# A change to a kernel

A Trainium2 kernel in raw Bass. Each change is traced through the code before it is run; then its result is given, and at the end why.

## The inputs

The reference program's inputs, by name, type and shape:

~~~text
x: float32 [6250, 256]
src: int32 [206250]
dst: int32 [206250]
edge_weight: float32 [206250]
L0_gnn_epsilon: float32 [1, 1]
L0_gnn_w1: float32 [512, 256]
L0_gnn_b1: float32 [512]
L0_gnn_g1: float32 [512]
L0_gnn_beta1: float32 [512]
L0_gnn_w2: float32 [256, 512]
L0_gnn_b2: float32 [256]
L0_gnn_g2: float32 [256]
L0_gnn_beta2: float32 [256]
L0_ffn_Wr: float32 [256, 8]
L0_ffn_br: float32 [8]
L0_ffn_ln_g: float32 [8, 256]
L0_ffn_ln_b: float32 [8, 256]
L0_ffn_W1: float32 [8, 256, 1024]
L0_ffn_b1: float32 [8, 1024]
L0_ffn_W2: float32 [8, 1024, 256]
L0_ffn_b2: float32 [8, 256]
~~~

## The kernel

This version passes the check below. Parts that the changes do not touch are left out, as marked.

~~~python
from contextlib import ExitStack
import concourse.bass as bass
from concourse import mybir
P = 128
F32 = mybir.dt.float32
I32 = mybir.dt.int32
ALU = mybir.AluOpType
ACT = mybir.ActivationFunctionType
AX_X = mybir.AxisListType.X
DVE = mybir.EngineType.DVE
LN_EPS = 1e-5
RING = 16
FREED = 4
SPAN = 2 * RING
SELS = 8
SUMS = 4
GROUP = 7
ROUTED = 2
HOTS = 4
class Chain:
    def __init__(self, eng, sem):
        self.eng, self.sem, self.n, self.before = eng, sem, 0, 0
    def __call__(self, ins):
        self.n += 1
        ins.then_inc(self.sem, 1)
        self.eng.wait_ge(self.sem, self.before + self.n)
    def enter(self, i, per):
        self.before = i * per
def interleave(node_work, sum_step, steps, share):
    ahead = next(node_work)
    for n in range(steps):
        sum_step(n)
        ahead -= share
        while ahead <= 0:
            ahead += next(node_work, 2 * SPAN)
    for _ in node_work:
        pass
def gnn_moe(nc, x, src_rows, dst_rows, weight_rows, src_cols, dst_cols, next_dst_cols, weight_cols, epsilon,
            w1t, w2t, gnn_rows, g1t, beta1t, wr, br, ln_gt, ln_bt, expert_w1, expert_w2,
            expert_b1t, expert_b2, consts, out):
    NODES, D = x.shape
    NT = NODES // P
    NG = NT // GROUP
    ET = src_rows.shape[0]
    STEPS = ET + NT - 1
    PASSES = STEPS // RING
    BORDER_PASSES = (NT - 1) // RING
    SPANS = ET // SPAN
    REST_PASSES = (ET - SPANS * SPAN) // RING
    TAIL_TILES = 3
    HID = w1t.shape[1]
    DC, HC = D // P, HID // P
    E, _, FF = expert_w1.shape
    FC = FF // P
    SLOT_TILES = (ROUTED * NODES + E * (P - 1)) // P
    BOUND = 512
    assert ET % RING == 0 and STEPS % (2 * SPAN) == 0 and (NT - 1) % RING == 0 and NG * GROUP == NT and D == 256 and FF == 1024
    x_scratch = nc.dram_tensor("normed_nodes", (NODES, D), F32, kind="Internal").ap()
    expert_in = nc.dram_tensor("expert_inputs", (NODES, D), F32, kind="Internal").ap()
    with ExitStack() as ctx:
        def sb(name, shape, dt=F32):
            return ctx.enter_context(nc.sbuf_tensor(name, shape, dt))
        def sem(name):
            return ctx.enter_context(nc.semaphore(name))
        region_a = sb("region_a", [P, E * DC * FF])
        region_b = sb("region_b", [P, E * FC * D])
        agg = sb("agg", [P, NT * D])
        const = sb("const", [P, 4 * P + 2])
        ident, before, iota, ones = (const[:, n * P:(n + 1) * P] for n in range(4))
        bank = [ctx.enter_context(nc.psum_tensor(f"bank{n}", [P, BOUND], F32)) for n in range(8)]
        xn = region_a[:, 0:NT * D]
        used = [0]
        def carve(n, dt=F32):
            at = used[0]
            used[0] += n
            assert used[0] <= E * FC * D
            view = region_b[:, at:at + n]
            return view if dt is F32 else view.bitcast(dt)
        w1_sb = sb("w1_sb", [P, DC * HID])
        w2_sb = sb("w2_sb", [P, HC * D])
        rows_sb = sb("rows_sb", [P, HID + 3 * D])
        b1_row, b2_row, g2_row, beta2_row = (rows_sb[:, a:b] for a, b in (
            (0, HID), (HID, HID + D), (HID + D, HID + 2 * D), (HID + 2 * D, HID + 3 * D)))
        small = sb("small", [P, 2 * HC + DC * E + E + 2 * E * DC + 1 + E * FC])
        at = 0
        views = []
        for width in (HC, HC, DC * E, E, E * DC, E * DC, 1, E * FC):
            views.append(small[:, at:at + width])
            at += width
        g1_col, beta1_col, wr_sb, br_row, ln_g_col, ln_b_col, eps_col, up_bias_col = views
        logits = sb("logits", [P, NT * E])
        share = sb("share", [P, ROUTED * NT])
        slot_from, slot_to = sb("slot_from", [P, SLOT_TILES], I32), sb("slot_to", [P, SLOT_TILES], I32)
        slot_share = sb("slot_share", [P, SLOT_TILES])
        tiles_used = sb("tiles_used", [P, 1], I32)
        tile_expert = sb("tile_expert", [P, P], I32)
        zeros = sb("zeros", [P, D])
        ln_eps = sb("ln_eps", [P, 1])
        in_order = sb("in_order", [P, 1], I32)
        COLS = STEPS + RING
        src_sb, lo_sb = carve(COLS, I32), carve(COLS, I32)
        rel_sb, wgt_sb, dstf = carve(COLS), carve(COLS), carve(ET)
        dst_sb = carve(ET, I32)
        gathered = carve(RING * D).rearrange("p (r d) -> p r d", r=RING)
        select = carve(SELS * P).rearrange("p (r d) -> p r d", r=SELS)
        staged = carve(2 * SPAN, I32)
        border = carve(3 * P + 3)
        border_rows = carve(3 * P)
        border_at = carve(1, I32)
        stats = carve(GROUP * 6)
        moments = carve(GROUP * 2)
        rstd, shift = carve(NT), carve(NT)
        fall_count, rel_now = carve(1), carve(1)
        at = NT * D
        views = []
        for width in (HID, HID, D, D, D, D, D, D, 6, 2, 1):
            views.append(region_a[:, at:at + width])
            at += width
        hidden, act1t, h0, h0t, second, x_tile, normed, yt, n_stats, n_moments, n_rstd = views
        assert at <= E * DC * FF
        next_dst = region_a[:, NT * D:NT * D + ET].bitcast(I32)
# ... lines 122 to 129 left out
        def carve_agg(n, dt=F32):
            at = used_agg[0]
            used_agg[0] += n
            assert used_agg[0] <= NT * D
            view = agg[:, at:at + n]
            return view if dt is F32 else view.bitcast(dt)
        x_in = carve_agg(2 * D).rearrange("p (r d) -> p r d", r=2)
        xt = carve_agg(2 * D).rearrange("p (r d) -> p r d", r=2)
# ... lines 138 to 151 left out
        s_edges = sem("edges_loaded")
        s_x = [sem(f"x_loaded{g}") for g in range(NG)]
        s_dst = sem("destinations_loaded")
        s_agg_clear = sem("sums_cleared")
# ... lines 156 to 158 left out
        s_dve = sem("dve_step")
        s_sqrt_in = sem("variance_ready")
        s_sqrt = sem("deviation_ready")
        s_scaling = sem("scale_and_shift_ready")
        s_xn = sem("normed_ready")
        s_xn_stored = sem("normed_stored")
        s_dstf = sem("dst_float_ready")
# ... lines 166 to 170 left out
        s_plan = sem("plan_ready")
        s_staged = sem("indices_staged")
        s_gather = [sem(f"gathered{n}") for n in range(RING)]
        s_select = sem("selection_ready")
        s_partial = sem("partial_sum_ready")
# ... lines 176 to 187 left out
        s_z1, s_z1t, s_a1, s_m2 = (sem(n) for n in ("z1_ready", "z1_turned", "act1_ready", "product2_ready"))
        s_y, s_yt, s_yc, s_lg, s_lt = (sem(n) for n in ("y_ready", "y_turned", "y_copied", "logits_ready", "logits_taken"))
        s_shift, s_exp, s_both, s_count, s_routed = (sem(n) for n in ("shifted_ready", "exponentials_ready", "choice_ready", "counts_ready", "routing_ready"))
        s_hot, s_token, s_share, s_used, s_slots = (sem(n) for n in (
            "slot_onehots_ready", "token_columns_ready", "share_columns_ready", "slot_onehots_used", "slot_lists_ready"))
        s_spare = sem("nobody_waits")
        s_weights = sem("expert_weights_loaded")
        s_xin = [sem(f"slot_rows_loaded{r}") for r in range(2)]
        s_bias = [sem(f"bias_loaded{r}") for r in range(2)]
        s_xt, s_xs, s_w1_now, s_f1, s_ge, s_f2, s_ys = (sem(n) for n in (
            "slot_rows_turned", "slot_rows_scaled", "up_weights_in_place", "up_ready", "gelu_ready", "down_ready", "down_biased"))
        s_y_free = sem("slot_output_added_and_free")
        s_y_added = [sem(f"slot_output_added{r}") for r in range(2)]
        s_from, s_to = sem("gather_index_staged"), sem("scatter_index_staged")
        s_yw = sem("slot_output_weighted")
        block = ctx.enter_context(nc.Block())
        def group_rows(dram, g):
            return dram[bass.ds(g * (GROUP * P), GROUP * P), :].rearrange("(t p) d -> p t d", p=P)
        def tiled(view):
            return view.rearrange("p (t d) -> p t d", d=D)
        PER_TILE = 13
        PARAMS = 11
        LOOKED = 2
        AHEAD = 2 * LOOKED
        PAIRS = (SLOT_TILES - LOOKED) // 2
        def last_tiles(eng, name):
            in_loop = eng.alloc_register(f"in_loop_{name}")
            eng.reg_mov(in_loop, 2 * PAIRS)
            return eng.If_lt(in_loop, eng.value_load(tiles_used[0:1, 0:1], min_val=0, max_val=SLOT_TILES))
        def over_tiles(eng, body):
            assert NT % HOTS == 1
            for t in range(HOTS):
                body(t, t)
            with eng.Fori(1, (NT - 1) // HOTS) as i:
                for b in range(HOTS):
                    body(i * HOTS + b, b)
            body(NT - 1, 0)
        @block.sync
        def _(sp):
            def load_x(g):
                sp.dma_start(tiled(xn[:, g * GROUP * D:(g + 1) * GROUP * D]), group_rows(x, g)).then_inc(s_x[g], 16)
            load_x(0)
            sp.dma_start(dst_sb, dst_cols).then_inc(s_dst, 16)
            sp.dma_start(next_dst, next_dst_cols).then_inc(s_dst, 16)
            sp.dma_start(const[:, :], consts).then_inc(s_const, 16)
            load_x(1)
            for dst, src in ((src_sb, src_cols), (wgt_sb, weight_cols)):
                sp.dma_start(dst[:, NT - 1:STEPS], src).then_inc(s_edges, 16)
            for g in range(2, NG):
                load_x(g)
            for g in range(NG):
                sp.wait_ge(s_xn, g + 1)
                sp.dma_start(group_rows(x_scratch, g), tiled(xn[:, g * GROUP * D:(g + 1) * GROUP * D])).then_inc(s_xn_stored, 16)
            params = ((w1_sb[:, :].rearrange("p (c n) -> p c n", c=DC), w1t.rearrange("(c p) n -> p c n", p=P)),
                      (w2_sb[:, :].rearrange("p (c n) -> p c n", c=HC), w2t.rearrange("(c p) n -> p c n", p=P)),
                      (rows_sb[:, :], gnn_rows.to_broadcast([P, HID + 3 * D])), (g1_col, g1t), (beta1_col, beta1t),
                      (wr_sb.rearrange("p (c n) -> p c n", c=DC), wr.rearrange("(c p) n -> p c n", p=P)),
                      (br_row, br.to_broadcast([P, E])), (ln_g_col, ln_gt), (ln_b_col, ln_bt),
                      (eps_col, epsilon.to_broadcast([P, 1])), (up_bias_col, expert_b1t))
            assert len(params) == PARAMS
            for dst, src in params:
                sp.dma_start(dst, src).then_inc(s_param, 16)
            sp.wait_ge(s_zero, 1)
            sp.dma_start(out[NODES:NODES + P, :], zeros[:, :]).then_inc(s_pad, 16)
            def node_rows(dram, t):
                return dram[bass.ds(t * P, P), :]
            sp.dma_start(x_tile, node_rows(x, 0)).then_inc(s_xg, 16)
            with sp.Fori(0, NT - 1) as t:
                sp.wait_ge(s_x1, t + 1)
                sp.dma_start(node_rows(out, t), x_tile).then_inc(s_x1_stored, 16)
                sp.wait_ge(s_x1_stored, t * 16 + 16)
                sp.wait_ge(s_y, t + 1)
                sp.dma_start(x_tile, node_rows(x, t + 1)).then_inc(s_xg, 16)
                sp.wait_ge(s_lt, t + 1)
                sp.dma_start(node_rows(expert_in, t), agg[:, bass.ds(t * D, D)]).then_inc(s_rows_stored, 16)
            sp.wait_ge(s_x1, NT)
            sp.dma_start(node_rows(out, NT - 1), x_tile).then_inc(s_x1_stored, 16)
# ... lines 265 to 274 left out
            def load_bias(j, r):
                e = sp.value_load(tile_expert[0:1, bass.ds(j, 1)], min_val=0, max_val=E - 1)
                sp.dma_start(bias[:, r, :], expert_b2[bass.ds(e, 1), :].to_broadcast([P, D])).then_inc(s_bias[r], 16)
            def slot_tile(j, r, m):
                more = not isinstance(j, int) or j + LOOKED < SLOT_TILES
                if more:
                    sp.wait_ge(s_ys, j + 2)
                    load_bias(j + LOOKED, r)
                    sp.wait_ge(s_y_added[r], m * 16 + 16)
                    sp.sem_inc(s_y_free, 1)
            sp.wait_ge(s_rows_stored, 16 * NT)
            for j in range(LOOKED):
                load_bias(j, j)
            with sp.Fori(0, PAIRS) as i:
                for r in range(2):
                    slot_tile(i * 2 + r, r, i)
            with last_tiles(sp, "sp"):
                for j in range(2 * PAIRS, SLOT_TILES):
                    slot_tile(j, j % 2, j // 2)
                for r in range(2):
                    sp.wait_ge(s_y_added[r], 16 * ((SLOT_TILES + 1 - r) // 2))
            for r in range(2):
                sp.wait_ge(s_bias[r], 16 * (PAIRS + 1))
        @block.scalar
        def _(act):
            act.wait_ge(s_eps, 1)
            for g in range(NG):
                of_group = slice(g * GROUP, (g + 1) * GROUP)
                act.wait_ge(s_sqrt_in, g + 1)
                nc.scalar.activation(rstd[:, of_group], moments[:, 1::2], ACT.Sqrt, bias=ln_eps[:, :]).then_inc(s_sqrt, 1)
                act.wait_ge(s_scaling, g + 1)
                for t in range(g * GROUP, (g + 1) * GROUP):
                    rows = xn[:, t * D:(t + 1) * D]
                    ins = nc.scalar.activation(rows, rows, ACT.Identity, bias=shift[:, t:t + 1], scale=rstd[:, t:t + 1])
                ins.then_inc(s_xn, 1)
            act.wait_ge(s_param, 16 * PARAMS)
            def deviation(t, n):
                act.wait_ge(s_var, t * 4 + n + 1)
                nc.scalar.activation(n_rstd, n_moments[:, 1:2], ACT.Sqrt, bias=ln_eps[:, :]).then_inc(s_dev, 1)
            def node_tile(t):
                act.wait_ge(s_h0t, t + 1)
                nc.scalar.copy(h0t, bank[4][:, 0:D]).then_inc(s_h0c, 1)
                deviation(t, 0)
                act.wait_ge(s_z1t, t + 1)
                for c in range(HC):
                    ins = nc.scalar.activation(act1t[:, c * P:(c + 1) * P], bank[6][:, c * P:(c + 1) * P], ACT.Relu,
                                               bias=beta1_col[:, c:c + 1], scale=g1_col[:, c:c + 1])
                ins.then_inc(s_a1, 1)
                deviation(t, 1)
                deviation(t, 2)
                act.wait_ge(s_yt, t + 1)
                nc.scalar.copy(yt, bank[4][:, 0:D]).then_inc(s_yc, 1)
                deviation(t, 3)
# ... lines 328 to 332 left out
            def token_columns(t, b):
                act.wait_ge(s_hot, t + 1)
                act.sem_inc(s_spare, 1)
                for c in range(ROUTED):
                    ins = nc.scalar.activation(col_values[:, b, c, 0:SLOT_TILES], hot[:, b, c, 1, 0:SLOT_TILES], ACT.Identity,
                                               scale=token_next[:, bass.ds(t, 1)])
                ins.then_inc(s_token, 1)
            over_tiles(act, token_columns)
            def slot_tile(j, r, e):
                for half in range(2):
                    act.wait_ge(s_f1, j * 2 + half + 1)
                    act.sem_inc(s_spare, 1)
                    for c in range(4):
                        at = half * 4 + c
                        ins = nc.scalar.activation(hid_t[:, r, at * P:(at + 1) * P], bank[2 * r + half][:, c * P:(c + 1) * P], ACT.Gelu,
                                                   bias=up_bias_col[:, bass.ds(e * FC + at, 1)])
                    ins.then_inc(s_ge, 1)
            act.wait_ge(s_routed, 1)
            with act.Fori(0, PAIRS) as i:
                for r in range(2):
                    e = act.value_load(tile_expert[0:1, bass.ds(i * 2 + r, 1)], min_val=0, max_val=E - 1)
                    slot_tile(i * 2 + r, r, e)
            with last_tiles(act, "act"):
                for j in range(2 * PAIRS, SLOT_TILES):
                    slot_tile(j, j % 2, act.value_load(tile_expert[0:1, j:j + 1], min_val=0, max_val=E - 1))
        @block.gpsimd
        def _(pool):
            nc.gpsimd.memset(zeros[:, :], 0.0).then_inc(s_zero, 1)
            nc.gpsimd.memset(ln_eps[:, :], LN_EPS).then_inc(s_eps, 1)
            nc.gpsimd.memset(agg[:, :], 0.0).then_inc(s_agg_clear, 1)
            pool.wait_ge(s_border_at, 1)
            for n, rows in enumerate((src_rows, dst_rows, weight_rows)):
                dst = border_rows[:, n * P:(n + 1) * P]
                pool.indirect_dma_start(dst[0:NT - 1, :] if n == 2 else dst[0:NT - 1, :].bitcast(I32), None, rows,
                                        bass.IndirectOffsetOnAxis(ap=border_at[0:NT - 1, :], axis=0)).then_inc(s_border_rows, 16)
            pool.wait_ge(s_xn_stored, 16 * NG)
            pool.wait_ge(s_plan, 1)
            pool.wait_ge(s_order, 1)
            nothing = pool.alloc_register("nothing")
            pool.reg_mov(nothing, 0)
            order = pool.value_load(in_order[0:1, 0:1], min_val=0, max_val=1)
            with pool.If_lt(nothing, order):
                with pool.Fori(0, STEPS // (2 * SPAN)) as i:
                    for half in range(2):
                        now = staged[:, half * SPAN:(half + 1) * SPAN]
                        nc.gpsimd.tensor_copy(now, src_sb[:, bass.ds(i * (2 * SPAN) + half * SPAN, SPAN)]).then_inc(s_staged, 1)
                        pool.wait_ge(s_staged, i * 2 + half + 1)
                        for n in range(SPAN):
                            if n % FREED == 0:
                                pool.wait_ge(s_partial, i * (2 * SPAN) + (half * SPAN + n + FREED))
                                pool.sem_inc(s_spare, 1)
                            pool.indirect_dma_start(gathered[:, n % RING, :], None, x_scratch,
                                                    bass.IndirectOffsetOnAxis(ap=now[:, n:n + 1], axis=0)).then_inc(s_gather[n % RING], 16)
            with pool.Else():
                with pool.Fori(0, ET) as t:
                    pool.wait_ge(s_any_free, t + 1)
                    nc.gpsimd.tensor_copy(staged[:, 0:1], src_sb[:, bass.ds(t + (NT - 1), 1)]).then_inc(s_any_staged, 1)
                    pool.wait_ge(s_any_staged, t + 1)
                    pool.sem_inc(s_spare, 1)
                    pool.indirect_dma_start(gathered[:, 0, :], None, x_scratch,
                                            bass.IndirectOffsetOnAxis(ap=staged[:, 0:1], axis=0)).then_inc(s_any_gathered, 16)
            def share_columns(t, b):
                pool.wait_ge(s_hot, t + 1)
                pool.sem_inc(s_spare, 1)
                nc.gpsimd.tensor_tensor(col_values[:, b, :, SLOT_TILES:2 * SLOT_TILES], hot[:, b, :, 1, 0:SLOT_TILES],
                                        share[:, :].rearrange("p (c t) -> p c t", c=ROUTED)[:, :, bass.ds(t, 1)].to_broadcast([P, ROUTED, SLOT_TILES]),
                                        ALU.mult).then_inc(s_share, 1)
            over_tiles(pool, share_columns)
            def gather_rows(j, r):
                nc.gpsimd.tensor_copy(from_now[:, r:r + 1], slot_from[:, bass.ds(j, 1)]).then_inc(s_from, 1)
                pool.wait_ge(s_from, j + 1)
                pool.sem_inc(s_spare, 1)
                pool.indirect_dma_start(x_in[:, r, :], None, expert_in, bass.IndirectOffsetOnAxis(ap=from_now[:, r:r + 1], axis=0)).then_inc(s_xin[r], 16)
            def add_outputs(j, r, m_last):
                if m_last is not None:
                    pool.wait_ge(s_y_added[1 - r], m_last * 16 + 16)
                    pool.sem_inc(s_spare, 1)
                nc.gpsimd.tensor_copy(to_now[:, r:r + 1], slot_to[:, bass.ds(j, 1)]).then_inc(s_to, 1)
                pool.wait_ge(s_to, j + 1)
                pool.wait_ge(s_yw, j + 1)
                pool.sem_inc(s_spare, 1)
                pool.indirect_dma_start(out, bass.IndirectOffsetOnAxis(ap=to_now[:, r:r + 1], axis=0), y_sb[:, r, :], None,
                                        compute_op=ALU.add).then_inc(s_y_added[r], 16)
            def slot_tile(j, r, m_last):
                if not isinstance(j, int) or j + AHEAD < SLOT_TILES:
                    pool.wait_ge(s_xt, j + (LOOKED + 1))
                    pool.sem_inc(s_spare, 1)
                    gather_rows(j + AHEAD, r)
                add_outputs(j, r, m_last)
# ... lines 422 to 430 left out
            POOL_PAIRS = (SLOT_TILES - AHEAD - 1) // 2
# ... lines 432 to 442 left out
        def _(pe):
            pe.sem_inc(s_partial, RING)
            pe.wait_ge(s_const, 16)
            pe.wait_ge(s_dstf, 1)
            CH = ET // 4
# ... lines 448 to 454 left out
            def turn(dst, src, chunks):
                for c in range(chunks):
                    ins = nc.tensor.transpose(dst[:, c * P:(c + 1) * P], src[:, c * P:(c + 1) * P], ident)
                return ins
            def sum_step(i, k):
                pe.wait_ge(s_select, i * RING + k + 1)
                pe.wait_ge(s_gather[k], i * 16 + 16)
                pe.wait_ge(s_added, i * RING + k + 1)
                nc.tensor.matmul(bank[k % SUMS][:, 0:D], select[:, k % SELS, :], gathered[:, k, :], start=True, stop=True).then_inc(s_partial, 1)
            def node_tile(t):
# ... lines 465 to 495 left out
            with pe.If_lt(tiles_done, order):
                with pe.Fori(0, BORDER_PASSES) as i:
                    for k in range(RING):
                        sum_step(i, k)
                pe.wait_ge(s_param, 16 * PARAMS)
                def spread(passes, first_tile):
                    steps = len(passes) * RING
                    def step(n):
                        sum_step(passes[n // RING], n % RING)
                    with pe.If_lt(tiles_done, first_tile):
                        interleave(node_tile(pe.snap(tiles_done, min_val=0, max_val=NT - 1)), step, steps, SPAN // steps)
                        pe.reg_add(tiles_done, tiles_done, 1)
                    with pe.Else():
                        for n in range(steps):
                            step(n)
# ... lines 511 to 516 left out
            with pe.Else():
                pe.wait_ge(s_param, 16 * PARAMS)
                with pe.Fori(0, ET) as t:
                    pe.wait_ge(s_any_gathered, t * 16 + 16)
                    pe.sem_inc(s_spare, 1)
                    with pe.Fori(0, NT) as n:
                        pe.wait_ge(s_any_select, t * NT + n + 1)
                        nc.tensor.matmul(bank[0][:, 0:D], select[:, 0, :], gathered[:, 0, :], start=True, stop=True).then_inc(s_any_partial, 1)
            def rest_of_tiles(first, end):
                with pe.Fori(first, end):
                    with pe.If_lt(tiles_done, NT):
                        for _ in node_tile(pe.snap(tiles_done, min_val=0, max_val=NT - 1)):
                            pass
                        pe.reg_add(tiles_done, tiles_done, 1)
            rest_of_tiles(0, TAIL_TILES)
            with pe.If_lt(tiles_done, NT):
                rest_of_tiles(TAIL_TILES, NT)
            pe.wait_ge(s_both, 1)
            nc.tensor.matmul(bank[0][:, 0:NT * E], before, both, start=True, stop=True).then_inc(s_count, 1)
            nc.tensor.matmul(bank[1][:, 0:NT * E], ones, both, start=True, stop=True).then_inc(s_count, 1)
            def invert(t, b):
                pe.wait_ge(s_token, t + 1)
                pe.wait_ge(s_share, t + 1)
                for c in range(ROUTED):
                    start = isinstance(t, int) and t == 0 and c == 0
                    stop = isinstance(t, int) and t == NT - 1 and c == ROUTED - 1
                    ins = nc.tensor.matmul(bank[6][:, 0:2 * SLOT_TILES], hot[:, b, c, 0, :], col_values[:, b, c, :], start=start, stop=stop)
                ins.then_inc(s_used, 1)
            over_tiles(pe, invert)
            pe.wait_ge(s_weights, 16 * 2 * E)
            def turn_rows(j, r, m):
                pe.wait_ge(s_xin[r], m * 16 + 16)
                for c in range(DC):
                    ins = nc.tensor.transpose(bank[4][:, c * P:(c + 1) * P], x_in[:, r, c * P:(c + 1) * P], ident)
                ins.then_inc(s_xt, 1)
            def up(j, r):
                pe.wait_ge(s_xs, j + 1)
                pe.wait_ge(s_w1_now, j + 1)
                for half in range(2):
                    for n in range(4):
                        for c in range(DC):
                            at = c * FF + (half * 4 + n) * P
                            ins = nc.tensor.matmul(bank[2 * r + half][:, n * P:(n + 1) * P], w1_now[:, r, at:at + P], xt[:, r, c * P:(c + 1) * P],
                                                   start=(c == 0), stop=(c == DC - 1))
                    ins.then_inc(s_f1, 1)
            def down(j, r, e):
                pe.wait_ge(s_ys, j + 1)
                for c in range(FC):
                    if c % 4 == 0:
                        pe.wait_ge(s_ge, j * 2 + c // 4 + 1)
                    w = w2_all[:, bass.ds(e * (FC * D) + c * D, D)]
                    ins = nc.tensor.matmul(bank[5][:, 0:D], hid_t[:, r, c * P:(c + 1) * P], w, start=(c == 0), stop=(c == FC - 1))
                ins.then_inc(s_f2, 1)
# ... lines 570 to 572 left out
            def slot_tile(j, r, m, e):
                if not isinstance(j, int) or j + 1 < SLOT_TILES:
                    up(j + 1, 1 - r)
                if m is not None:
                    turn_rows(j + 2, r, m + 1)
                down(j, r, e)
            with pe.Fori(0, PAIRS) as i:
                for r in range(2):
                    e = pe.value_load(tile_expert[0:1, bass.ds(i * 2 + r, 1)], min_val=0, max_val=E - 1)
                    slot_tile(i * 2 + r, r, i, e)
            with last_tiles(pe, "pe"):
                for j in range(2 * PAIRS, SLOT_TILES):
                    e = pe.value_load(tile_expert[0:1, j:j + 1], min_val=0, max_val=E - 1)
                    slot_tile(j, j % 2, j // 2 if j + 2 < SLOT_TILES else None, e)
        @block.vector
        def _(dve):
            chain = Chain(dve, s_dve)
            GE = NT * E
            def norm_group(g):
                dve.wait_ge(s_x[g], 16)
                for k in range(GROUP):
                    t = g * GROUP + k
                    ins = dve.bn_stats(stats[:, k * 6:k * 6 + 6], xn[:, t * D:(t + 1) * D])
                chain(ins)
                for k in range(GROUP):
                    ins = dve.bn_aggr(moments[:, 2 * k:2 * k + 2], stats[:, k * 6:k * 6 + 6])
                ins.then_inc(s_sqrt_in, 1)
            def scale_and_shift(g):
                of_group = slice(g * GROUP, (g + 1) * GROUP)
                dve.wait_ge(s_sqrt, g + 1)
                chain(dve.reciprocal(rstd[:, of_group], rstd[:, of_group]))
                dve.scalar_tensor_tensor(out=shift[:, of_group], in0=moments[:, 0::2], scalar=-1.0, in1=rstd[:, of_group],
                                         op0=ALU.mult, op1=ALU.mult).then_inc(s_scaling, 1)
            norm_group(0)
            dve.wait_ge(s_dst, 32)
# ... lines 608 to 611 left out
            norm_group(1)
            dve.memset(src_sb[:, STEPS:COLS], 0)
            scale_and_shift(1)
            CH = ET // 4
# ... lines 616 to 618 left out
            chain(ins)
            chain(dve.tensor_scalar(lo_sb[:, NT - 1:STEPS], lo_sb[:, NT - 1:STEPS], 7, None, ALU.arith_shift_right))
            lo_f = gathered[:, 0:7, :].rearrange("p r d -> p (r d)")[:, 0:ET]
            chain(dve.tensor_copy(lo_f, lo_sb[:, NT - 1:STEPS]))
            dve.scalar_tensor_tensor(out=rel_sb[:, NT - 1:STEPS], in0=lo_f, scalar=-128.0, in1=dstf, op0=ALU.mult, op1=ALU.add)
            junk = gathered[:, 7:14, :].rearrange("p r d -> p (r d)")[0:NT - 1, 0:ET]
            cnt, base, dead = (border[0:NT - 1, 3 * P + n:3 * P + n + 1] for n in range(3))
            dve.wait_ge(s_const, 16)
            border_of = const[0:NT - 1, 4 * P:4 * P + 1]
            chain(dve.tensor_scalar(junk, lo_f[0:NT - 1, :], border_of, None, ALU.is_lt))
            chain(dve.tensor_reduce(cnt, junk, AX_X, ALU.add))
            dve.tensor_scalar(dead, cnt, 0.5, 65536.0, ALU.is_lt, ALU.mult)
            dve.tensor_scalar(border_at[0:NT - 1, :], cnt, -1.0, 0.0, ALU.add, ALU.max).then_inc(s_border_at, 1)
            for g in (2, 3):
                norm_group(g)
                scale_and_shift(g)
            dve.wait_ge(s_fall_count, 1)
            dve.tensor_scalar(in_order[:, :], bank[7][:, 0:1], 0.5, None, ALU.is_lt).then_inc(s_order, 1)
            dve.wait_ge(s_border_rows, 48)
            chain(dve.tensor_scalar(base, border_of, -128.0, None, ALU.mult))
            dve.tensor_copy(border[0:NT - 1, 0:P], border_rows[0:NT - 1, 0:P].bitcast(I32))
            dve.tensor_copy(border[0:NT - 1, 2 * P:3 * P], border_rows[0:NT - 1, 2 * P:3 * P])
            chain(dve.tensor_scalar(base, base, dead, None, ALU.add))
            dve.tensor_scalar(border[0:NT - 1, P:2 * P], border_rows[0:NT - 1, P:2 * P].bitcast(I32), base, None, ALU.add).then_inc(s_border_in, 1)
            for g in (4, 5, 6):
                norm_group(g)
                scale_and_shift(g)
            dve.wait_ge(s_border_t, 3)
            dve.wait_ge(s_edges, 32)
            dve.memset(rel_sb[:, STEPS:COLS], 0.0)
            dve.memset(wgt_sb[:, STEPS:COLS], 0.0)
            dve.tensor_scalar(lo_sb[:, 0:NT - 1], iota[:, 0:NT - 1], 1.0, None, ALU.add)
            dve.tensor_copy(src_sb[:, 0:NT - 1], bank[4][:, 0:NT - 1])
            dve.tensor_copy(rel_sb[:, 0:NT - 1], bank[5][:, 0:NT - 1])
            chain(dve.tensor_copy(wgt_sb[:, 0:NT - 1], bank[6][:, 0:NT - 1]))
            dve.sem_inc(s_added, SUMS)
            dve.sem_inc(s_plan, 1)
            dve.wait_ge(s_agg_clear, 1)
            def build_select(n, k):
                dve.tensor_scalar(select[:, k % SELS, :], iota, rel_sb[:, bass.ds(n, 1)], wgt_sb[:, bass.ds(n, 1)],
                                  ALU.is_equal, ALU.mult).then_inc(s_select, 1)
            def sum_step(i, k, tile):
                dve.wait_ge(s_partial, i * RING + k + RING)
                build_select(i * RING + k + SELS - 1, k + SELS - 1)
                dve.wait_ge(s_added, i * RING + k + SUMS)
                dve.wait_ge(s_partial, i * RING + k + RING + 1)
                rows = agg[:, bass.ds(tile * D, D)]
                dve.tensor_tensor(rows, rows, bank[k % SUMS][:, 0:D], ALU.add).then_inc(s_added, 1)
            def node_tile(t):
                own = Chain(dve, s_node)
                own.enter(t, PER_TILE)
                def moments_of(view):
                    own(dve.bn_stats(n_stats, view))
                    dve.sem_inc(s_spare, 1)
                    dve.bn_aggr(n_moments, n_stats).then_inc(s_var, 1)
                def normalise(dst, src, n):
                    dve.wait_ge(s_dev, t * 4 + n + 1)
                    own(dve.reciprocal(n_rstd, n_rstd))
                    return dve.tensor_scalar(dst, src, n_moments[:, 0:1], n_rstd, ALU.subtract, ALU.mult)
                yield 1
                cols = bass.ds(t * D, D)
                dve.scalar_tensor_tensor(out=h0, in0=xn[:, cols], scalar=eps_col, in1=agg[:, cols], op0=ALU.mult, op1=ALU.add).then_inc(s_h0, 1)
                yield 5
                dve.wait_ge(s_m1, t + 1)
# ... lines 683 to 692 left out
                own(normalise(second, second, 1))
                own(dve.tensor_tensor(second, second, g2_row, ALU.mult))
                yield 1
                own(dve.tensor_tensor(second, second, beta2_row, ALU.add))
# ... lines 697 to 709 left out
                dve.wait_ge(s_lg, t + 1)
                dve.tensor_tensor(logits[:, bass.ds(t * E, E)], bank[5][:, 0:E], br_row, ALU.add).then_inc(s_lt, 1)
                assert own.n == PER_TILE, own.n
            def tiles_of(i):
                return nc.values_load_multi_w_load_instructions(
                    lo_sb[0:1, bass.ds(i * RING, RING)], engines=[DVE], min_val=0, max_val=NT - 1,
                    skip_runtime_bounds_check_because="node numbers are below the padded count")[1]
            tiles_done = dve.alloc_register("tiles_done_dve")
# ... lines 718 to 720 left out
            with dve.If_lt(tiles_done, order):
                for n in range(SELS - 1):
                    build_select(n, n)
                with dve.Fori(0, BORDER_PASSES) as i:
                    tiles = tiles_of(i)
                    for k in range(RING):
                        sum_step(i, k, tiles[k])
                dve.wait_ge(s_param, 16 * PARAMS)
                def spread(passes):
                    steps, tiles = len(passes) * RING, []
                    def step(n):
                        if n % RING == 0 and n > 0:
                            tiles[:] = tiles_of(passes[n // RING])
                        sum_step(passes[n // RING], n % RING, tiles[n % RING])
                    first_tiles = tiles_of(passes[0])
                    with dve.If_lt(tiles_done, first_tiles[0]):
                        tiles[:] = first_tiles
                        interleave(node_tile(dve.snap(tiles_done, min_val=0, max_val=NT - 1)), step, steps, SPAN // steps)
                        dve.reg_add(tiles_done, tiles_done, 1)
                    with dve.Else():
                        tiles[:] = first_tiles
                        for n in range(steps):
                            step(n)
                with dve.Fori(0, SPANS) as i:
                    spread([i * 2 + BORDER_PASSES, i * 2 + (BORDER_PASSES + 1)])
                for i in range(PASSES - REST_PASSES, PASSES):
                    spread([i])
                dve.wait_ge(s_added, SUMS + STEPS)
            with dve.Else():
                dve.wait_ge(s_param, 16 * PARAMS)
                dve.sem_inc(s_any_free, 1)
                with dve.Fori(0, ET) as t:
                    own = Chain(dve, s_any_own)
                    own.enter(t, 1 + 2 * NT)
                    own(dve.tensor_copy(rel_now, dstf[:, bass.ds(t, 1)]))
                    dve.sem_inc(s_spare, 1)
                    with dve.Fori(0, NT) as n:
                        dve.tensor_scalar(select[:, 0, :], iota, rel_now, wgt_sb[:, bass.ds(t + (NT - 1), 1)],
                                          ALU.is_equal, ALU.mult).then_inc(s_any_select, 1)
                        dve.wait_ge(s_any_select, t * NT + n + 1)
                        dve.tensor_scalar(rel_now, rel_now, -float(P), None, ALU.add).then_inc(s_any_own, 1)
                        dve.wait_ge(s_any_partial, t * NT + n + 1)
                        rows = agg[:, bass.ds(n * D, D)]
                        dve.tensor_tensor(rows, rows, bank[0][:, 0:D], ALU.add).then_inc(s_any_own, 1)
                        dve.wait_ge(s_any_own, t * (1 + 2 * NT) + n * 2 + 3)
                    dve.sem_inc(s_any_free, 1)
            def rest_of_tiles(first, end):
                with dve.Fori(first, end):
                    with dve.If_lt(tiles_done, NT):
                        for _ in node_tile(dve.snap(tiles_done, min_val=0, max_val=NT - 1)):
                            pass
                        dve.reg_add(tiles_done, tiles_done, 1)
            rest_of_tiles(0, TAIL_TILES)
            with dve.If_lt(tiles_done, NT):
                rest_of_tiles(TAIL_TILES, NT)
            dve.wait_ge(s_lt, NT)
            def te(view):
                return view.rearrange("p (t e) -> p t e", e=E)
            def over_experts(per_tok):
                return per_tok.rearrange("p (t e) -> p t e", e=1).to_broadcast([P, NT, E])
            def over_tokens(per_e):
                return per_e.rearrange("p (t e) -> p t e", t=1).to_broadcast([P, NT, E])
# ... lines 783 to 785 left out
            rank = ahead[4]
            chain(dve.tensor_scalar(rank, iota[:, 0:E], -1.0, float(E), ALU.mult, ALU.add))
            dve.wait_ge(s_exp, 1)
            chain(dve.tensor_reduce(total, te(scores), AX_X, ALU.add))
            chain(dve.reciprocal(total, total))
            chain(dve.tensor_tensor(te(scores), te(scores), over_experts(total), ALU.mult))
            for c, onehot in enumerate((onehot0, onehot1)):
                weight = share[:, c * NT:(c + 1) * NT]
                chain(dve.tensor_reduce(weight, te(scores), AX_X, ALU.max))
                chain(dve.tensor_tensor(te(work), te(scores), over_experts(weight), ALU.is_equal))
                chain(dve.tensor_tensor(te(work), te(work), over_tokens(rank), ALU.mult))
                chain(dve.tensor_reduce(key_top, te(work), AX_X, ALU.max))
                chain(dve.tensor_tensor(te(onehot), te(work), over_experts(key_top), ALU.is_equal))
                if c == 0:
                    chain(dve.scalar_tensor_tensor(out=scores, in0=onehot, scalar=-2.0, in1=scores, op0=ALU.mult, op1=ALU.add))
            dve.tensor_tensor(both, onehot0, onehot1, ALU.add).then_inc(s_both, 1)
            chain(dve.tensor_tensor(denom, share[:, 0:NT], share[:, NT:2 * NT], ALU.add))
            chain(dve.reciprocal(denom, denom))
            for c in range(ROUTED):
                dve.tensor_tensor(share[:, c * NT:(c + 1) * NT], share[:, c * NT:(c + 1) * NT], denom, ALU.mult)
            dve.wait_ge(s_count, 2)
            chain(dve.tensor_copy(running, bank[1][:, 0:GE]))
# ... lines 808 to 827 left out
            chain(dve.tensor_tensor(start_e, ends_e, tiles_f, ALU.subtract))
            chain(dve.tensor_scalar(start_e, start_e, float(P), None, ALU.mult))
            dve.wait_ge(s_rows_stored, 16 * NT)
            chain(dve.tensor_tensor(dst_buf, src_buf, bank[1][:, 0:GE], ALU.subtract))
            chain(dve.tensor_tensor(dst_buf, dst_buf, bank[0][:, 0:GE], ALU.add))
            chain(dve.tensor_tensor(te(dst_buf), te(dst_buf), over_tokens(start_e), ALU.add))
            for c, onehot in enumerate((onehot0, onehot1)):
                chain(dve.tensor_tensor(work, onehot, dst_buf, ALU.mult))
                chain(dve.tensor_reduce(slot[:, c * NT:(c + 1) * NT], te(work), AX_X, ALU.add))
            j_of = iota.rearrange("p (j e) -> p j e", e=1).to_broadcast([P, P, E])
# ... lines 838 to 843 left out
            row, col = (row_and_col.rearrange("p (t c k) -> p c t k", c=ROUTED, k=2)[:, :, :, k] for k in range(2))
            dve.tensor_scalar(token_next, iota[:, 0:NT], float(P), const[:, 4 * P:4 * P + 1], ALU.mult, ALU.add)
            chain(dve.tensor_copy(slot_int, slot))
            chain(dve.tensor_scalar(slot_int, slot_int, 7, None, ALU.arith_shift_right))
            chain(dve.tensor_copy(col, slot_int.rearrange("p (c t) -> p c t", c=ROUTED)))
            chain(dve.scalar_tensor_tensor(out=row, in0=col, scalar=-float(P), in1=slot.rearrange("p (c t) -> p c t", c=ROUTED),
                                           op0=ALU.mult, op1=ALU.add))
            def onehots(t, b):
                if not isinstance(t, int) or t >= HOTS:
                    dve.wait_ge(s_used, t - (HOTS - 1))
                dve.tensor_tensor(hot[:, b, :, :, :].rearrange("p c k n -> p (c k) n"),
                                  iota.rearrange("p (m n) -> p m n", m=1).to_broadcast([P, ROUTED * 2, P]),
                                  row_and_col[:, bass.ds(t * (ROUTED * 2), ROUTED * 2)].rearrange("p (m n) -> p m n", n=1).to_broadcast([P, ROUTED * 2, P]),
                                  ALU.is_equal).then_inc(s_hot, 1)
            over_tiles(dve, onehots)
# ... lines 859 to 861 left out
            dve.tensor_scalar(slot_from[:, :], token_of, -1.0, 0.0, ALU.add, ALU.max)
            chain(dve.tensor_scalar(empty, token_of, 0.5, const[:, 4 * P:4 * P + 1], ALU.is_lt, ALU.mult))
            chain(dve.scalar_tensor_tensor(out=empty, in0=token_of, scalar=-1.0, in1=empty, op0=ALU.add, op1=ALU.add))
            dve.tensor_scalar(past_nodes, token_of, 0.5, float(NODES), ALU.is_lt, ALU.mult).then_inc(s_slots, 1)
            dve.wait_ge(s_slots, 1)
            dve.tensor_tensor(slot_to[:, :], past_nodes, empty, ALU.add).then_inc(s_slots, 1)
            def scale_rows(j, r, e):
                dve.wait_ge(s_xt, j + 1)
                for c in range(DC):
                    at = bass.ds(e * DC + c, 1)
                    ins = dve.tensor_scalar(xt[:, r, c * P:(c + 1) * P], bank[4][:, c * P:(c + 1) * P], ln_g_col[:, at], ln_b_col[:, at], ALU.mult, ALU.add)
                ins.then_inc(s_xs, 1)
            def place_w1(r, e):
                dve.tensor_copy(w1_now[:, r, :], w1_all[:, bass.ds(e * (DC * FF), DC * FF)]).then_inc(s_w1_now, 1)
            def take_output(j, r, m):
                dve.wait_ge(s_y_free, j + 1)
                dve.wait_ge(s_bias[r], m * 16 + 16)
                dve.wait_ge(s_f2, j + 1)
                dve.tensor_tensor(y_sb[:, r, :], bank[5][:, 0:D], bias[:, r, :], ALU.add).then_inc(s_ys, 1)
                dve.wait_ge(s_ys, j + 2)
                dve.tensor_scalar(y_sb[:, r, :], y_sb[:, r, :], slot_share[:, bass.ds(j, 1)], None, ALU.mult).then_inc(s_yw, 1)
            dve.sem_inc(s_y_free, 2)
            dve.sem_inc(s_ys, 1)
# ... lines 885 to 889 left out
            def slot_tile(j, r, m, e_after):
                if e_after is not None:
                    dve.wait_ge(s_f1, j * 2 + 2)
                    dve.sem_inc(s_spare, 1)
                    place_w1(r, e_after)
                    scale_rows(j + 2, r, e_after)
                take_output(j, r, m)
# ... lines 897 to 904 left out
def kernel(**inputs):
# ... lines 906 to 909 left out
    N, D = inp["x"].shape
# ... lines 911 to 914 left out
    tiles = -(-edges // (P * RING)) * RING
    def rows(a, fill):
        b = np.full((tiles * P,), fill, a.dtype)
        b[:edges] = a
        return b.reshape(tiles, P)
    src, dst, wgt = rows(inp["src"], 0), rows(inp["dst"], nodes - 1), rows(inp["edge_weight"], 0)
    k = np.arange(P, dtype=np.float32)
    consts = np.concatenate([np.eye(P), k[:, None] < k[None, :], np.tile(k, (P, 1)), np.ones((P, P)), k[:, None] + 1, k[:, None]], axis=1).astype(np.float32)
    def tcol(a, w):
        return np.ascontiguousarray(a.reshape(-1, P).T)
# ... lines 925 to 941 left out
    args = [nc.dram_tensor(n, a.shape, mybir.dt.from_np(a.dtype), kind="ExternalInput").ap() for n, a in arrays.items()]
    out = nc.dram_tensor("out", (nodes + P, D), F32, kind="ExternalOutput").ap()
# ... lines 944 to 947 left out
~~~

## The check

Each version is built for the chip and then run in the instruction-level simulator with its race detector on. The run must end, and the outputs must be finite and agree with the reference within bounds. A version can fail by a data race, a semaphore race, a deadlock, NaN or inf, wrong values, a read of memory that it has not written, or a refusal by the build. The simulator fills memory that was never written with NaN and refuses most reads of bytes that still belong to an earlier tile.

## Change 1, to the kernel above

~~~diff
--- before.py
+++ after.py
@@ -47,7 +47,7 @@
     BORDER_PASSES = (NT - 1) // RING
     SPANS = ET // SPAN
     REST_PASSES = (ET - SPANS * SPAN) // RING
-    TAIL_TILES = 3
+    TAIL_TILES = 2
     HID = w1t.shape[1]
     DC, HC = D // P, HID // P
     E, _, FF = expert_w1.shape
@@ -97,7 +97,7 @@
         zeros = sb("zeros", [P, D])
         ln_eps = sb("ln_eps", [P, 1])
         in_order = sb("in_order", [P, 1], I32)
-        COLS = STEPS + RING
+        COLS = STEPS + SPAN
         src_sb, lo_sb = carve(COLS, I32), carve(COLS, I32)
         rel_sb, wgt_sb, dstf = carve(COLS), carve(COLS), carve(ET)
         dst_sb = carve(ET, I32)
@@ -206,6 +206,7 @@
         def tiled(view):
             return view.rearrange("p (t d) -> p t d", d=D)
         PER_TILE = 13
+        SHARED = 4
         PARAMS = 11
         LOOKED = 2
         AHEAD = 2 * LOOKED
@@ -236,7 +237,7 @@
             for g in range(2, NG):
                 load_x(g)
             for g in range(NG):
-                sp.wait_ge(s_xn, g + 1)
+                sp.wait_ge(s_xn, g + 1 if g < NG - 1 else NG + 1)
                 sp.dma_start(group_rows(x_scratch, g), tiled(xn[:, g * GROUP * D:(g + 1) * GROUP * D])).then_inc(s_xn_stored, 16)
             params = ((w1_sb[:, :].rearrange("p (c n) -> p c n", c=DC), w1t.rearrange("(c p) n -> p c n", p=P)),
                       (w2_sb[:, :].rearrange("p (c n) -> p c n", c=HC), w2t.rearrange("(c p) n -> p c n", p=P)),
@@ -303,7 +304,7 @@
                 act.wait_ge(s_sqrt_in, g + 1)
                 nc.scalar.activation(rstd[:, of_group], moments[:, 1::2], ACT.Sqrt, bias=ln_eps[:, :]).then_inc(s_sqrt, 1)
                 act.wait_ge(s_scaling, g + 1)
-                for t in range(g * GROUP, (g + 1) * GROUP):
+                for t in range(g * GROUP, (g + 1) * GROUP - (SHARED if g == NG - 1 else 0)):
                     rows = xn[:, t * D:(t + 1) * D]
                     ins = nc.scalar.activation(rows, rows, ACT.Identity, bias=shift[:, t:t + 1], scale=rstd[:, t:t + 1])
                 ins.then_inc(s_xn, 1)
@@ -372,12 +373,16 @@
             pool.reg_mov(nothing, 0)
             order = pool.value_load(in_order[0:1, 0:1], min_val=0, max_val=1)
             with pool.If_lt(nothing, order):
+                def stage(first, half):
+                    nc.gpsimd.tensor_copy(staged[:, half * SPAN:(half + 1) * SPAN], src_sb[:, bass.ds(first, SPAN)]).then_inc(s_staged, 1)
+                stage(0, 0)
                 with pool.Fori(0, STEPS // (2 * SPAN)) as i:
                     for half in range(2):
                         now = staged[:, half * SPAN:(half + 1) * SPAN]
-                        nc.gpsimd.tensor_copy(now, src_sb[:, bass.ds(i * (2 * SPAN) + half * SPAN, SPAN)]).then_inc(s_staged, 1)
                         pool.wait_ge(s_staged, i * 2 + half + 1)
                         for n in range(SPAN):
+                            if n == RING + FREED:
+                                stage(i * (2 * SPAN) + (half + 1) * SPAN, 1 - half)
                             if n % FREED == 0:
                                 pool.wait_ge(s_partial, i * (2 * SPAN) + (half * SPAN + n + FREED))
                                 pool.sem_inc(s_spare, 1)
@@ -643,6 +648,11 @@
             for g in (4, 5, 6):
                 norm_group(g)
                 scale_and_shift(g)
+            dve.wait_ge(s_scaling, NG)
+            for t in range(NT - SHARED, NT):
+                rows = xn[:, t * D:(t + 1) * D]
+                ins = dve.tensor_scalar(rows, rows, rstd[:, t:t + 1], shift[:, t:t + 1], ALU.mult, ALU.add)
+            ins.then_inc(s_xn, 1)
             dve.wait_ge(s_border_t, 3)
             dve.wait_ge(s_edges, 32)
             dve.memset(rel_sb[:, STEPS:COLS], 0.0)
~~~

### Trace

1. The hunks in order.
 - `TAIL_TILES` 3 to 2: trip counts of `rest_of_tiles` on PE and DVE.
 - `COLS = STEPS + SPAN`: widths of `src_sb`, `lo_sb`, `rel_sb`, `wgt_sb` in `region_b`, and the offset of each carve after them up to `rel_now`.
 - `SHARED = 4`: new constant.
 - SP: the last store to `x_scratch` waits `s_xn` at `NG + 1`.
 - ACT: the last group normalises fewer tiles of `xn`.
 - Pool: `stage` copies `src_sb` to `staged` ahead, one copy before the loop and one per half at n = 20; `s_staged`.
 - DVE: four tiles of `xn` are normalised with `rstd` and `shift`, and `s_xn` is incremented.

2. Sizes. The groups 0, 1, (2, 3), (4, 5, 6) give NG = 7 and NT = 49. `BORDER_PASSES` is 3, and `STEPS % 64 == 0` with STEPS = ET + 48 gives ET = 16 mod 64. `region_a` needs 49*256 = 12544 columns plus the node views, so E = 8 and `region_b` has 16384 columns. The four wider views add 4*16 = 64 columns. The carve total is 4*(ET+80) + 2*ET + 4096 + 1024 + 64 + 387 + 384 + 1 + 42 + 14 + 98 + 2 = 6*ET + 6432. With ET = 1552 that is 15744, and with ET = 1616 it is 16128. The next legal ET, 1680, gives 16512, but the passing code would then have had 16448 and failed its own assert. No legal ET lies between, so `assert used[0] <= E * FC * D` still holds.

3. `TAIL_TILES`. Could PE and DVE disagree on how many node tiles run? Both call `rest_of_tiles(0, TAIL_TILES)` and then, under `If_lt(tiles_done, NT)`, `rest_of_tiles(TAIL_TILES, NT)`. With 2 left over, the first loop does both and the second is skipped. With 3 left over, the first does two, the second enters, and its guard admits one. With none left, every inner guard refuses. Every tile from `tiles_done` to 48 runs once on each engine, because 2 + 47 guarded trips cover up to 49 tiles. SP and ACT count by tile number, so the split does not matter to them.

4. Who normalises tiles 42 to 48? ACT's range for g = 6 is 42 to 49 - 4, so 42, 43, 44; `ins` is defined. DVE covers `range(45, 49)`. All seven are written once, with no overlap. ACT computes x*rstd + shift. DVE computes `ALU.mult` by `rstd`, then `ALU.add` of `shift`, the same value. Both scalars are fp32 [P, 1] operands in SBUF, legal for VectorE.

5. Are `rstd` and `shift` landed for DVE? The Trainium skill's VectorE page warns that a per-partition scalar just written by the same engine can be read stale without a semaphore. Here `shift` is written with `.then_inc(s_scaling, 1)`, and `dve.wait_ge(s_scaling, NG)` waits for all seven. `rstd` went through `chain(dve.reciprocal(...))`. The raw rows have been read by `bn_stats`, whose last instruction was chained in `norm_group(6)`, and x was loaded under `s_x[6]`. In-place rows of equal shape keep the same pattern. Read-after-write is closed by the wait.

6. `s_xn` now has two incrementers. Can DVE's increment meet an early wait? The waits are 1, 2, ..., 6 for g = 0..5, and 8 for g = 6. DVE increments only after `s_scaling` is 7, which needs `s_sqrt` at 7. ACT issues sqrt(6) after the last Identity of group 5 on its strict FIFO, and that Identity carries the sixth increment. So `s_xn` is already 6 when DVE adds. The value 7 may come from either engine, but nobody printed waits for 7. The value 8 needs both. SP's final store is therefore ordered after ACT's tiles 42..44 and DVE's 45..48.

7. Later readers of `xn`. `node_tile` on DVE reads `xn[:, cols]`. Tiles by ACT reach it through `s_xn`, the store, `s_xn_stored` at 16*NG on Pool, a gather, the matmul and `s_partial`. The new tiles are DVE's own writes, and the same route returns to DVE. DVE's new block stands before `s_border_t` and needs nothing from a store, so no cycle forms: SP waits on DVE, and DVE waits only on its own scaling.

8. `s_staged` values. `stage(0, 0)` gives 1. At i = 0, half 0 waits 1; at n = 20 `stage(32, 1)` gives 2. Half 1 waits 2; at n = 20 `stage(64, 0)` gives 3. At i = 1, half 0 waits 3. A middle trip i = 10: half 0 waits 21, stages 672 into half 1 for 22; half 1 waits 22 and stages 704, which is i = 11's first column. Indices and counts agree, each from Pool alone.

9. Is a half overwritten while its gathers still read their offsets? The `stage` at n = 20 precedes the wait at n = 20, so the last wait was at n = 16, for base + 20. `pe.sem_inc(s_partial, RING)` supplies 16, so base + 4 matmuls are complete. For base = 32: the wait is 52, so steps 0..35 are done. Each waited on `s_gather[k]`, so all gathers of the other half (0..31) have landed. Matmuls complete in order. The overwrite is ordered.

10. Last trip. Half 1 stages from (i+1)*64 = STEPS, reading `src_sb[:, STEPS:STEPS + 32]`. The new COLS ends exactly there. `dve.memset(src_sb[:, STEPS:COLS], 0)` writes all 32 columns, before chained instructions on DVE and before `s_plan`, on which Pool waits. With the old COLS, 16 columns would have been outside. Neither an out-of-range nor an unwritten read occurs.

11. That last copy raises `s_staged` to one more than any wait. It reads `src_sb` and writes `staged`, both in `region_b`, which the expert weights later occupy. Is the weight load ordered after it? The copy is followed on Pool by the gathers 20..31 of the last half, which are on the route to the final matmuls and sums. No wait on the copy's own completion stands between. The Trainium skill says a Pool instruction's completion gates whatever waits on its semaphore and does not hold back the next Pool instruction. The lines that load the weights and their waits are left out, so this access cannot be closed on the printed text; it remains a possible race only. In time it is separated by the last matmuls and at least the tail node tiles.

12. `gathered` slot reuse. The wait at n = 20 still follows: base + 24 means step base + 7 done, and gathers 20..23 reuse slots 4..7, last used by steps base + 4..7. The condition is unchanged. In the `Else` branch, `staged[:, 0:1]` is used alone, since `stage(0, 0)` is inside `If_lt`.

13. Weighing. Build limits, values, semaphore counts and the two-incrementer `s_xn` close on the lines above. The riskiest new access is the final unused `stage`. Its bounds are closed by `COLS = STEPS + SPAN` and the memset, while its order against the weight load rests on unprinted waits. The forecast is a pass, with a data race at that copy as the main alternative.

Verdict before the run: it passes the check (chance of passing: 69 in 100).

### Result

The version failed with a data race.

~~~text
RaceCondition: Single-core race (core 0)
WRITE(region_b) without proper synchronization with prior op READ(region_b) which is Pool instruction #1715, but this WRITE is only synchronized with Pool instructions through #1682.
Prior Instruction I-1120 :  PL TensorCopy out=[dt.int32@region_b_set+15136:[[16384, 128], [1, 32]]] in=[dt.int32@region_b_set:R[Pool_tmp_1125][[16384, 128], [1, 32]]]  update:S[indices_staged]++1
Current Instruction I-6323 : DVE TensorTensor wait:S[dve_step]>=24 out=[dt.float32@region_b_set+1568:[[16384, 128], [1, 392]]] in=[dt.float32@logits_set:[[392, 128], [1, 392]], dt.float32@region_b_set+2744:[[16384, 128], [1, 49], [0, 8]]] op=AluOpType.subtract  update:S[shifted_ready]++1
~~~

## Trying a fix

Step 11 found it: Pool #1715 is that last unused copy, into column 15136 (half 0, ET = 1616), reading 1664..1695; the DVE subtract writes 1568..1959. #1682, 33 earlier, fits the previous copy. Waiting before gathers 24..31 restores the old route for every reuse.

~~~diff
--- before.py
+++ after.py
@@ -384,4 +384,6 @@
                             if n == RING + FREED:
                                 stage(i * (2 * SPAN) + (half + 1) * SPAN, 1 - half)
+                            if n == RING + 2 * FREED:
+                                pool.wait_ge(s_staged, i * 2 + half + 2)
                             if n % FREED == 0:
                                 pool.wait_ge(s_partial, i * (2 * SPAN) + (half * SPAN + n + FREED))
~~~

At n = 24 the copies issued number i * 2 + half + 2, so the new wait can be met; the last asks for 53 and none follows. Gathers 24..31 then carry the copy's completion through matmuls and sums to DVE and to whatever loads region_b afterwards. No column is added. Left are an unprinted consumer or a later fault that the first race hid; both look less likely than a pass. Chance of passing: 89 in 100.

The patched version passed the check.

The pass confirms that the copy lacked an order, and the patched version, not run on a chip, cures it. The wait stands in every half, though only the last copy lacked one; elsewhere the next half's wait asks for the same count. Given up is the copy's overlap with gathers 24..31. "for every reuse" and "whatever loads region_b afterwards" reach into left-out lines. No other printed `nc.gpsimd.tensor_copy` lacks a wait.

## Why change 1 failed

The rule is the Trainium skill's, from its GPSIMD page: completion gates whatever waits on the instruction's semaphore and does not hold back the next Pool instruction. Before the change, `pool.wait_ge(s_staged, i * 2 + half + 1)` followed every copy, ahead of its gathers.

On a chip the reported pair would be harmless by the code: the copied indices feed no gather, so reading overwritten columns changes nothing. A chip run is not run.

The trace in hindsight. Step 11 saw that "No wait on the copy's own completion stands between", then looked for one partner only, the weight load, and let elapsed time ("In time it is separated by the last matmuls") stand beside a missing order. Step 13 turned that open access into a forecast of a pass.

The printed code already gave the count: stages raise `s_staged` to `STEPS // SPAN + 1`, and the highest wait was one less. `region_b` is sized `E * FC * D` for expert weights, so its carved views are reused, and a later writer there has no order with this copy unless a wait that covers the copy's completion leads to it, directly or through other engines. The partner in the message is a write to DVE scratch, which the step did not consider.

Step 2 left ET at 1552 or 1616; the printed offset settles 1616, and its total of 16128 holds. Step 4's "the same value" is too strong: the Trainium skill gives ScalarE one fused rounding, and no step showed that this VectorE pair rounds alike, so equality to the bit was not shown.

To carry over. When a copy is moved a trip ahead of its wait, count increments against the highest wait. The surplus last copy gets no completion order from those waits, even if its data is unused, and every later reuse of its source or destination must be checked against it.
